# A change to a kernel

A Trainium2 kernel in raw Bass for eight cores. Each change is traced through the code before it is run; then its result is given, and at the end why.

## The inputs

From the reference program:

~~~python
kernel_name = 'mk_seq_postln_d1_jaxref_r4_db0c2b'
~~~

The reference program's inputs, by name, type and shape, before any split over the cores:

~~~text
L0_attn_hidden_states: float32 [2, 2048, 512]
L0_attn_Wq: float32 [512, 512]
L0_attn_bq: float32 [512]
L0_attn_Wk: float32 [256, 512]
L0_attn_bk: float32 [256]
L0_attn_Wv: float32 [256, 512]
L0_attn_bv: float32 [256]
L0_attn_Wo: float32 [512, 512]
L0_attn_bo: float32 [512]
L0_attn_rand_matrix: float32 [16, 32]
L0_ffn_gate_W_packed: int32 [4096, 256]
L0_ffn_gate_scales: float32 [4096, 16]
L0_ffn_up_W_packed: int32 [4096, 256]
L0_ffn_up_scales: float32 [4096, 16]
L0_ffn_down_W_packed: int32 [512, 2048]
L0_ffn_down_scales: float32 [512, 128]
~~~

## The kernel

This version passes the check below. Parts that the changes do not touch are left out, as marked.

~~~python
from contextlib import ExitStack
import concourse.bass as bass
from concourse import mybir
ALU = mybir.AluOpType
ACT = mybir.ActivationFunctionType
AX = mybir.AxisListType
F32 = mybir.dt.float32
F16 = mybir.dt.float16
I32 = mybir.dt.int32
U16 = mybir.dt.uint16
U8 = mybir.dt.uint8
F8 = mybir.dt.float8e5
P = 128
CORES = 8
HID = 512
HEADS = 16
KV_HEADS = 8
GROUP = HEADS // KV_HEADS
D = HID // HEADS
E = D // 2
BATCH = 2
SEQ = 2048
TOKENS = BATCH * SEQ
MLP = 4096
TB = TOKENS // CORES
QUARTERS = SEQ // TB
TT = TB // P
KT = HID // P
KVW = KV_HEADS * D
QKV = HID + 2 * KVW
HALF_HEADS = HEADS // 2
HALF_ROWS = TB // 2
QK_JOBS = (KVW + HID) // P
JOBS_OF = (range(0, 4), range(4, 6))
NORM_HEADS = KV_HEADS + HEADS
FIRST_HEADS = KV_HEADS + HALF_HEADS
UNITS = 2 * TT
CH = 512
CHUNKS = MLP // CH
NT = CH // P
UC = 512
UNIT_KINDS = (("hidden", 0), ("hidden", 1), ("hidden", 2), ("down", 0), ("hidden", 3), ("down", 1))
UPC = len(UNIT_KINDS)
ALL_UNITS = CHUNKS * UPC
UW = 2 * UC
WBUF = UPC * 2 * UW
HALVES = ((0, 0), (0, 1), (1, 0))
W_SCALE = 256.0
X1_SCALE = 1024.0
FFN_SCALE = 256.0
INTER_SCALE = 0.25
G_SCALE = X1_SCALE * FFN_SCALE
FP4_BITS = 2.0 ** 14
LN_EPS = 1e-5
NORM_EPS = 1e-6
TWO_PI = 6.283185307179586
HALF_TURN = 3.1415925
ROUND = 1.5 * 2.0 ** 23
GELU_C = 0.7978845608028654
GELU_A = 0.044715
RSQRT_SEED = float(0x5F3759DF - (2 << 23) - (1 << 31))
WARM_UPS = 10
LATE_WARM_UPS = 4
PAIRS = HALF_HEADS * KV_HEADS
SCORE_SCALE = -2.0 * GROUP / D
SCORE_SHIFT = GROUP * E / D / SCORE_SCALE
O_SCALE = 8.0
ATT_SCALE = SCORE_SCALE / (O_SCALE * W_SCALE)
C_IDENT = 0
C_ONES4 = C_IDENT + P
ONES_AT = FIRST_HEADS - 4
C_SIGN = C_ONES4 + 2 * FIRST_HEADS - 4
C_BIAS = C_SIGN + 1
C_END = C_BIAS + QK_JOBS
S_SUM, S_MEAN, S_SQUARES, S_VAR, S_ROOT, S_STEP, S_DEV, S_VAR64, S_SHIFT, S_EPS, S_LAST, S_LAST_END, S_END = range(0, 52, 4)
BOTH = ((0, HALF_ROWS), (HALF_ROWS, TB))
HALF_TURNS_FROM = 0
FIRST_HALVES = 3
TURNS = ([(0, nt, lo, hi) for lo, hi in BOTH for nt in range(FIRST_HALVES)] + [(0, nt, 0, TB) for nt in range(FIRST_HALVES, NT)] +
         [(c, nt, 0, TB) for c in range(1, CHUNKS - 1) for nt in range(NT)] +
         [(CHUNKS - 1, nt, 0, TB) for nt in range(HALF_TURNS_FROM)] +
         [(CHUNKS - 1, nt, lo, hi) for lo, hi in BOTH for nt in range(HALF_TURNS_FROM, NT)])
LAST = len(TURNS)
def downs_before(turn):
    return sum((hi - lo) // P for _, _, lo, hi in TURNS[:max(turn, 0)])
def downs_of_row(rt):
    if rt >= TT // 2:
        return downs_before(LAST - 2) + 2 * (rt - TT // 2 + 1)
    return downs_before(last_turn(CHUNKS - 1, rt * P)) + rt + 1
def last_turn(chunk, row=None):
    return max(t for t, (c, _, lo, hi) in enumerate(TURNS) if c == chunk and (row is None or lo <= row < hi))
def turn_that_held(turn):
    _, nt, lo, hi = TURNS[turn]
    return max((t for t in range(turn) if TURNS[t][1] == nt and TURNS[t][2] < hi and lo < TURNS[t][3]), default=-1)
def squared_ahead(turn):
    return 0 < turn < LAST and all(hi - lo == TB for _, _, lo, hi in TURNS[turn - 1:turn + 1])
def unit_of(chunk, kind, n):
    return chunk * UPC + UNIT_KINDS.index((kind, n))
def units_of_turn(turn):
    return UNIT_PLAN.get(turn, ())
class Own:
    def __init__(self, eng, sem):
        self.eng, self.sem, self.n = eng, sem, 0
    def tick(self, ins):
        ins.then_inc(self.sem, 1)
        self.n += 1
    def wait(self, but=0):
        self.eng.wait_ge(self.sem, self.n - but)
    def done(self, ins):
        self.tick(ins)
        self.wait()
def build(nc, xblk, x_rows, wqkv_d, wo_d, r_d, consts_d, bv_d, bo_d, table_d, codes_d, scales_d, out):
    with ExitStack() as ctx:
        def sb(name, cols, dt=F32):
            return ctx.enter_context(nc.sbuf_tensor(name, [P, cols], dt))
        def sem(name):
            return ctx.enter_context(nc.semaphore(name))
        def carve(t, off, cols, dt=F32):
            size = 2 if t.dtype == F16 else 4
            nbytes = cols * (2 if dt in (F16, U16) else 4)
            v = t[:, off // size:(off + nbytes) // size]
            return v if t.dtype == dt else v.bitcast(dt)
        WCOLS = QKV // 2
        PART = KT * WCOLS
        ZA = sb("zone_a", HALF_HEADS * KV_HEADS * TT * D)
        ZB = sb("zone_b", QK_JOBS * 3 * TB)
        ZC = sb("zone_c", 2 * 2 * PART, F16)
        ZD = sb("zone_d", 4 * HALF_HEADS * KV_HEADS * E)
        W0 = sb("weights_0", WBUF, F16)
        XT = sb("x_transposed", 2 * KT * TB, F16)
        WO = sb("wo_rows", KT * HID)
        XROWS = sb("rows", TT * HID)
        TAB = sb("rotary_table", 2 * TB)
        ANG = sb("angles", 512 + TT * KV_HEADS * E + HALF_HEADS * E)
        V = sb("values", TT * KVW)
        OT = sb("o_transposed", 2 * KT * P)
        CODES = sb("code_ring", 2 * UC, I32)
        SCL = sb("scale_ring", 2 * UC)
        C8 = sb("codes8", 2 * UC, U8)
        BITS = sb("fp4_bits", 2 * UW, U8)
        SIGN = sb("fp4_sign", UW, U8)
        W32 = sb("weights32", 2 * UW)
        misc_cols = (("cst", C_END), ("rdir", 2 * 4 * E), ("bv", KVW), ("bo", HID), ("norms", TT * NORM_HEADS), ("roots", TB),
                     ("score", UNITS * HALF_HEADS * KV_HEADS), ("stat", S_END), ("biases", QK_JOBS), ("scratch", 1),
                     ("turns", 2 * FIRST_HEADS * E))
        MISC = sb("misc", sum(n for _, n in misc_cols))
        part_of, at = {}, 0
        for name, n in misc_cols:
            part_of[name] = MISC[:, at:at + n]
            at += n
        cst, bv, bo, stat = (part_of[n] for n in ("cst", "bv", "bo", "stat"))
        biases, scratch, turns = (part_of[n] for n in ("biases", "scratch", "turns"))
        rdir = part_of["rdir"]
        roots = part_of["roots"]
        norms = [part_of["norms"][:, lo * TT:hi * TT].rearrange("p (t n) -> p t n", t=TT)
                 for lo, hi in ((0, FIRST_HEADS), (FIRST_HEADS, NORM_HEADS))]
        score = part_of["score"].rearrange("p (u n) -> p u n", u=UNITS)
        ident = cst[:, C_IDENT:C_IDENT + P]
        wraw = carve(ZA, 0, 2 * PART).rearrange("p (c k n) -> p c k n", c=2, k=KT)
        xs = carve(ZA, 8 * PART, KT * TB).rearrange("p (k n) -> p k n", k=KT)
        ring32 = [carve(ZB, 8 * TB * k, 2 * TB) for k in range(QK_JOBS)]
        squares = carve(ZB, QK_JOBS * 8 * TB, QK_JOBS * TB).rearrange("p (s n) -> p s n", s=QK_JOBS)
        prod = [carve(z, 0, HALF_HEADS * KV_HEADS * TT * D).rearrange("p (h g t d) -> p h g t d", h=HALF_HEADS,
                                                                    g=KV_HEADS, t=TT) for z in (ZA, ZB)]
        weights = [W0[:, :], carve(ZA, 0, WBUF, F16), carve(ZB, 0, WBUF, F16)]
        wqkv = ZC[:, :].rearrange("p (c h k n) -> p c h k n", c=2, h=2, k=KT)
        zbuf = carve(ZC, 0, 2 * TB).rearrange("p (b n) -> p b n", b=2)
        gelu = carve(ZC, 8 * TB, 2 * TB).rearrange("p (b n) -> p b n", b=2)
        inter32 = carve(ZC, 16 * TB, 2 * TB).rearrange("p (b n) -> p b n", b=2)
        dif = ZD[:, :].rearrange("p (u n) -> p u n", u=4)
        inter = carve(ZD, 0, NT * 2 * TB, F16).rearrange("p (s h n) -> p s h n", s=NT, h=2)
        xt = XT[:, :].rearrange("p (h k n) -> p h k n", h=2, k=KT)
        wo = WO[:, :].rearrange("p (k n) -> p k n", k=KT)
        rows = XROWS[:, :].rearrange("p (t n) -> p t n", t=TT)
        tab = TAB[:, :].rearrange("p (c n) -> p c n", c=2)
        pool_queries = ANG[:, 512 + TT * KV_HEADS * E:]
        key_angles = ANG[:, 512:512 + TT * KV_HEADS * E].rearrange("p (t n) -> p t n", t=TT)
        wo_halves = carve(ZC, 0, 2 * KT * HID, F16).rearrange("p (h k n) -> p h k n", h=2, k=KT)
        ot = carve(ZC, 4 * KT * HID, 2 * 2 * KT * P, F16).rearrange("p (b h n) -> p b h n", b=2, h=2)
        warm = carve(V, 0, TB, F16)
        val = V[:, :].rearrange("p (t n) -> p t n", t=TT)
        ot32 = OT[:, :].rearrange("p (b n) -> p b n", b=2)
        def heads_of(half):
            return 4 * len(JOBS_OF[half])
        def unit_weights(u, half):
            base = ((u % UPC) * 2 + half) * UW
            return weights[(u // UPC) % 3][:, base:base + UW]
        def hidden_weight(c, m, kt, half, nt):
            base = (kt % 2) * UC + (kt // 2 * 2 + m) * P
            return unit_weights(unit_of(c, "hidden", nt), half)[:, base:base + P]
        def down_weight(c, nt, half):
            return unit_weights(unit_of(c, "down", nt // 2), half)[:, (nt % 2) * UC:(nt % 2 + 1) * UC]
        def two(t, n, cols):
            return t[:, (n % 2) * cols:(n % 2 + 1) * cols]
        def by_nibble(v):
            return v.rearrange("p (n c) -> p n c", n=2)
        bank = [ctx.enter_context(nc.psum_tensor(f"bank{b}", [P, 512], F32))[:, :] for b in range(8)]
        job, value_bank, norm_bank = bank[0:4] + bank[0:2], bank[2:4], bank[6]
        feat = (bank[4:6], bank[7:8])
        score_bank = bank[3]
        row_bank = bank[0:2] + bank[6:8]
        gate, up, down = bank[4:6], bank[2:4], row_bank
        x_loaded = [sem(f"x_loaded_{k}") for k in range(KT)]
        wraw_loaded = [[sem(f"wraw_loaded_{c}_{k}") for k in range(KT)] for c in range(2)]
        constants_loaded, table_loaded = sem("constants_loaded"), sem("table_loaded")
        biases_loaded = sem("out_biases_loaded")
        wo_loaded, rows_loaded, rows_biased = sem("wo_loaded"), sem("rows_loaded"), sem("rows_biased")
        codes_loaded = [sem(f"codes_loaded_{b}") for b in range(2)]
        scales_loaded = [sem(f"scales_loaded_{b}") for b in range(2)]
        zeroed = sem("zeroed")
        x_hi, x_lo = sem("x_hi"), sem("x_lo")
        wqkv_hi, wqkv_lo = sem("wqkv_hi"), sem("wqkv_lo")
        wraw_scaled, wqkv_lo_pool = sem("wraw_scaled"), sem("wqkv_lo_pool")
        prepared = sem("prepared")
        job_ready, rotated = sem("job_ready"), sem("rotated")
        value_ready, value_used = sem("value_ready"), sem("value_used")
        squared = sem("squared")
        norm_summed, norm_ready, norm_turned = sem("norm_summed"), sem("norm_ready"), sem("norm_turned")
        norm_used = sem("norm_inverted")
        feat_ready, feat_used = sem("feat_ready"), sem("feat_used")
        dif_ready, dif_ready_pool, dif_used = sem("dif_ready"), sem("dif_ready_pool"), sem("dif_used")
        pool_angles_ready = sem("pool_angles_ready")
        sin_ready, sin2_ready = sem("sin_ready"), sem("sin2_ready")
        score_ready = sem("score_ready")
        prod_ready, prod_ready_pool = sem("prod_ready"), sem("prod_ready_pool")
        sum_ready = sem("sum_ready")
        ot_kept, ot_lo = sem("ot_kept"), sem("ot_lo")
        wo_scaled, wo_hi, wo_lo = sem("wo_scaled"), sem("wo_hi"), sem("wo_lo")
        att_ready, x1_ready, tr_ready = sem("att_ready"), sem("x1_ready"), sem("tr_ready")
        x1_hi, x1_lo = sem("x1_hi"), sem("x1_lo")
        c8_ready, w32_ready = sem("c8_ready"), sem("w32_ready")
        weight_hi, weight_lo = sem("weight_hi"), sem("weight_lo")
        gate_ready, up_ready = sem("gate_ready"), sem("up_ready")
        gate_squared, z_ready, tanh_ready = sem("gate_squared"), sem("z_ready"), sem("tanh_ready")
        inter_ready, inter_hi, inter_lo = sem("inter_ready"), sem("inter_hi"), sem("inter_lo")
        down_ready = sem("down_ready")
        mean_ready, spread_ready = sem("mean_ready"), sem("spread_ready")
        deviation_ready, x1_shift_ready = sem("deviation_ready"), sem("x1_shift_ready")
        last_moments_ready = sem("last_moments_ready")
        shift_ready, out_ready, out_shifted = sem("shift_ready"), sem("out_ready"), sem("out_shifted")
        out_written = sem("out_written")
        own_sem, own_dq_sem = sem("vector_own"), sem("vector_own_dequant")
        block = ctx.enter_context(nc.Block())
        def ge(eng, semaphore, value):
            if value > 0:
                eng.wait_ge(semaphore, value)
        def stat_of(base, of_rows):
            return stat[:, base + of_rows.start:base + of_rows.stop]
        def raw_score(u):
            if u in POOL_UNITS:
                return score[:, u, :]
            at = DVE_UNITS.index(u)
            return score_bank[:, at * PAIRS:(at + 1) * PAIRS]
        def product_operands(n):
            rt, tt = divmod(n, TT)
            half, quarter = divmod(rt, 2)
            shape = [P, HALF_HEADS // 2, KV_HEADS, D]
            heads = slice(quarter * (HALF_HEADS // 2), (quarter + 1) * (HALF_HEADS // 2))
            return (prod[half][:, heads, :, tt, :],
                    raw_score(half * TT + tt).rearrange("p (h g) -> p h g", g=KV_HEADS)[:, heads, :].unsqueeze(3)
                    .to_broadcast(shape),
                    val[:, tt, :].rearrange("p (g d) -> p g d", d=D).unsqueeze(1).to_broadcast(shape))
        def difference_operands(u, queries):
            shape = [P, HALF_HEADS, KV_HEADS, E]
            return (dif[:, u % 4, :].rearrange("p (h g e) -> p h g e", h=HALF_HEADS, g=KV_HEADS),
                    queries.rearrange("p (h e) -> p h e", e=E).unsqueeze(2).to_broadcast(shape),
                    key_angles[:, u % TT, :].rearrange("p (g e) -> p g e", e=E).unsqueeze(1).to_broadcast(shape))
        def differences_by_vector(below):
            return below - sum(1 for u in POOL_DIFFERENCES if u < below)
        def products_by(pool, below):
            order = [n for step, n in (POOL_ORDER if pool else VECTOR_ORDER) if step == "product"]
            return max(i + 1 for i, n in enumerate(order) if n < below)
        @block.sync
        def _(sp):
            def load_weights(k):
                sp.dma_start(wraw[:, 1, k, :], wqkv_d[1, k]).then_inc(wraw_loaded[1][k], 16)
            for k in range(KT):
                sp.dma_start(xs[:, k, :], xblk[:, k * TB:(k + 1) * TB]).then_inc(x_loaded[k], 16)
            sp.dma_start(cst, consts_d).then_inc(constants_loaded, 16)
            sp.dma_start(rdir, r_d).then_inc(constants_loaded, 16)
            sp.dma_start(TAB[:, :], table_d).then_inc(table_loaded, 16)
            def load_unit(u):
                ge(sp, c8_ready, u - 1)
                sp.dma_start(two(CODES, u, UC), codes_d[u]).then_inc(codes_loaded[u % 2], 16)
                ge(sp, w32_ready, u - 1)
                sp.dma_start(two(SCL, u, UC), scales_d[u]).then_inc(scales_loaded[u % 2], 16)
            load_unit(0)
            for k in range(KT):
                load_weights(k)
            load_unit(1)
            sp.dma_start(bv, bv_d.partition_broadcast(P)).then_inc(biases_loaded, 16)
            sp.dma_start(bo, bo_d.partition_broadcast(P)).then_inc(biases_loaded, 16)
            sp.dma_start(rows, x_rows.rearrange("t p n -> p t n")).then_inc(rows_loaded, 16)
            sp.dma_start(WO[:, :], wo_d).then_inc(wo_loaded, 16)
            for u in range(2, ALL_UNITS):
                load_unit(u)
            for rt in range(TT):
                if rt == TT - 1:
                    sp.wait_ge(out_ready, 1)
                else:
                    sp.wait_ge(out_shifted, rt + 1)
                sp.dma_start(out[rt * P:(rt + 1) * P, :], rows[:, rt, :]).then_inc(out_written, 16)
            sp.wait_ge(out_written, 16 * TT)
        @block.gpsimd
        def _(pool):
            def x_low(k):
                pool.wait_ge(x_hi, k + 1)
                nc.gpsimd.tensor_tensor(xt[:, 1, k, :], xs[:, k, :], xt[:, 0, k, :], ALU.subtract).then_inc(x_lo, 1)
            def weights_low(k):
                pool.wait_ge(wqkv_hi, KT + k + 1)
                nc.gpsimd.tensor_tensor(wqkv[:, 1, 1, k, :], wraw[:, 1, k, :], wqkv[:, 1, 0, k, :],
                                        ALU.subtract).then_inc(wqkv_lo_pool, 1)
            def rows_bias(rt):
                if rt == 0:
                    pool.wait_ge(biases_loaded, 16 * 2)
                    pool.wait_ge(rows_loaded, 16)
                nc.gpsimd.tensor_tensor(rows[:, rt, :], rows[:, rt, :], bo, ALU.add).then_inc(rows_biased, 1)
            for k in range(KT):
                x_low(k)
            for k in range(KT):
                weights_low(k)
            def product(n):
                rt, tt = divmod(n, TT)
                pool.wait_ge(score_ready, POOL_UNITS.index(rt // 2 * TT + tt) + 1)
                pool.wait_ge(value_used, tt // 2 + 1)
                to, scores, values = product_operands(n)
                nc.gpsimd.tensor_tensor(to, scores, values, ALU.mult).then_inc(prod_ready_pool, 1)
            def difference(u):
                pool.wait_ge(pool_angles_ready, POOL_DIFFERENCES.index(u) + 1)
                ge(pool, dif_used, u - 3)
                to, of_queries, of_keys = difference_operands(u, pool_queries)
                nc.gpsimd.tensor_tensor(to, of_queries, of_keys, ALU.subtract).then_inc(dif_ready_pool, 1)
            def wo_low(_):
                pool.wait_ge(wo_hi, 1)
                nc.gpsimd.tensor_tensor(wo_halves[:, 1], wo, wo_halves[:, 0], ALU.subtract).then_inc(wo_lo, 1)
            def turned_low(rt):
                pool.wait_ge(ot_kept, rt + 1)
                nc.gpsimd.tensor_tensor(ot[:, rt % 2, 1, :], ot32[:, rt % 2, :], ot[:, rt % 2, 0, :],
                                        ALU.subtract).then_inc(ot_lo, 1)
            steps = {"wo_low": wo_low, "turned_low": turned_low, "rows_bias": rows_bias, "product": product, "dif": difference}
            for step, n in POOL_ORDER:
                steps[step](n)
        @block.scalar
        def _(act):
            def weights_high(c, k):
                act.wait_ge(wraw_loaded[c][k], 16)
                nc.scalar.activation(wqkv[:, c, 0, k, :], wraw[:, c, k, :], ACT.Copy, scale=W_SCALE).then_inc(wqkv_hi, 1)
            def second_weights_high(k):
                act.wait_ge(wraw_loaded[1][k], 16)
                nc.scalar.activation(wraw[:, 1, k, :], wraw[:, 1, k, :], ACT.Copy, scale=W_SCALE).then_inc(wraw_scaled, 1)
                act.wait_ge(wraw_scaled, k + 1)
                nc.scalar.activation(wqkv[:, 1, 0, k, :], wraw[:, 1, k, :], ACT.Copy).then_inc(wqkv_hi, 1)
            def square(k):
                act.wait_ge(job_ready, k + 1)
                nc.scalar.activation(squares[:, k, :], job[k], ACT.Square, bias=biases[:, k:k + 1]).then_inc(squared, 1)
            def root(half):
                act.wait_ge(norm_summed, half + 1)
                count = heads_of(half)
                nc.scalar.activation(roots[0:count, :], norm_bank[0:count, :], ACT.Sqrt).then_inc(norm_ready, 1)
            def sine(u):
                if u in POOL_DIFFERENCES:
                    act.wait_ge(dif_ready_pool, POOL_DIFFERENCES.index(u) + 1)
                else:
                    act.wait_ge(dif_ready, differences_by_vector(u + 1))
                nc.scalar.activation(dif[:, u % 4, :], dif[:, u % 4, :], ACT.Sin, scale=HALF_TURN).then_inc(sin_ready, 1)
                act.wait_ge(sin_ready, u + 1)
                nc.scalar.activation(dif[:, u % 4, :], dif[:, u % 4, :], ACT.Square).then_inc(sin2_ready, 1)
            def rescore(u):
                act.wait_ge(dif_used, u + 1)
                nc.scalar.activation(score[:, u, :], score[:, u, :], ACT.Copy,
                                     bias=SCORE_SHIFT).then_inc(score_ready, 1)
            def wo_split(k):
                if k == 0:
                    act.wait_ge(wo_loaded, 16)
                    act.wait_ge(value_ready, 2)
                    act.wait_ge(job_ready, QK_JOBS)
                nc.scalar.activation(wo[:, k, :], wo[:, k, :], ACT.Copy, scale=W_SCALE).then_inc(wo_scaled, 1)
                act.wait_ge(wo_scaled, k + 1)
                last = nc.scalar.activation(wo_halves[:, 0, k, :], wo[:, k, :], ACT.Copy)
                if k == KT - 1:
                    last.then_inc(wo_hi, 1)
            def turned(rt):
                act.wait_ge(sum_ready, rt + 1)
                ge(act, att_ready, rt - 1)
                nc.scalar.activation(ot[:, rt % 2, 0, :], row_bank[rt], ACT.Copy, scale=O_SCALE)
                nc.scalar.activation(ot32[:, rt % 2, :], row_bank[rt], ACT.Copy, scale=O_SCALE).then_inc(ot_kept, 1)
            def keep_high(rt):
                act.wait_ge(tr_ready, rt + 1)
                nc.scalar.activation(xt[:, 0, :, rt * P:(rt + 1) * P], row_bank[rt].rearrange("p (k n) -> p k n", k=KT),
                                     ACT.Copy, scale=X1_SCALE).then_inc(x1_hi, 1)
            def narrow(u):
                act.wait_ge(codes_loaded[u % 2], 16 * (u // 2 + 1))
                ge(act, w32_ready, u - 1)
                nc.scalar.activation(two(C8, u, UC),
                                     two(CODES, u, UC).bitcast(U8).rearrange("p (n four) -> p n four", four=4)[:, :, 0],
                                     ACT.Copy).then_inc(c8_ready, 1)
            def weight_high(u):
                act.wait_ge(w32_ready, u + 1)
                chunk = u // UPC
                if u % UPC == 0:
                    if chunk == 1:
                        act.wait_ge(sum_ready, TT // 2)
                    elif chunk == 2:
                        act.wait_ge(sum_ready, TT)
                    elif chunk >= 3:
                        act.wait_ge(down_ready, downs_before(last_turn(chunk - 3) + 1))
                nc.scalar.activation(unit_weights(u, 0), two(W32, u, UW), ACT.Copy).then_inc(weight_hi, 1)
            def gate_square(t):
                _, _, lo, hi = TURNS[t]
                act.wait_ge(gate_ready, t + 1)
                ge(act, inter_ready, t - 1)
                nc.scalar.activation(zbuf[:, t % 2, lo:hi], gate[t % 2][:, lo:hi], ACT.Square,
                                     scale=GELU_A ** 0.5 / G_SCALE).then_inc(gate_squared, 1)
            def tanh(t):
                _, _, lo, hi = TURNS[t]
                act.wait_ge(z_ready, t + 1)
                nc.scalar.activation(zbuf[:, t % 2, lo:hi], zbuf[:, t % 2, lo:hi], ACT.Tanh,
                                     scale=GELU_C / G_SCALE).then_inc(tanh_ready, 1)
            def spread(n):
                norm, rt = divmod(n, TT)
                act.wait_ge(mean_ready, n + 1)
                nc.scalar.activation(row_bank[rt], rows[:, rt, :], ACT.Square, bias=stat[:, S_MEAN + rt:S_MEAN + rt + 1],
                                     accum_out=stat[:, S_SQUARES + rt:S_SQUARES + rt + 1]).then_inc(spread_ready, 1)
            def deviation(of_rows, norm):
                act.wait_ge(spread_ready, norm * TT + of_rows.stop)
                nc.scalar.activation(stat_of(S_DEV, of_rows), stat_of(S_SQUARES, of_rows), ACT.Sqrt,
                                     bias=stat[:, S_EPS:S_EPS + 1], scale=4.0 / HID).then_inc(deviation_ready, 1)
            def last_deviation():
                act.wait_ge(last_moments_ready, 1)
                nc.scalar.activation(stat[:, S_DEV + 3:S_DEV + 4], stat[:, S_LAST + 7:S_LAST + 8], ACT.Sqrt,
                                     bias=stat[:, S_EPS:S_EPS + 1], scale=4.0).then_inc(deviation_ready, 1)
            def standardise_x1(rt):
                act.wait_ge(x1_shift_ready, rt // 2 + 1)
                nc.scalar.activation(rows[:, rt, :], rows[:, rt, :], ACT.Identity, bias=stat[:, S_SHIFT + rt:S_SHIFT + rt + 1],
                                     scale=stat[:, S_ROOT + rt:S_ROOT + rt + 1]).then_inc(x1_ready, 1)
            def standardise(rt):
                act.wait_ge(shift_ready, rt // 2 + 1)
                nc.scalar.activation(rows[:, rt, :], rows[:, rt, :], ACT.Identity, bias=stat[:, S_SHIFT + rt:S_SHIFT + rt + 1],
                                     scale=stat[:, S_ROOT + rt:S_ROOT + rt + 1]).then_inc(out_shifted, 1)
            def table_of(function):
                nc.scalar.activation(stat[:, S_EPS + 1:S_EPS + 2], stat[:, S_EPS:S_EPS + 1], function)
            def inter_high(t):
                _, nt, lo, hi = TURNS[t]
                act.wait_ge(inter_ready, t + 1)
                ge(act, down_ready, downs_before(turn_that_held(t) + 1))
                nc.scalar.activation(inter[:, nt, 0, lo:hi], inter32[:, t % 2, lo:hi], ACT.Copy).then_inc(inter_hi, 1)
            for k in range(KT):
                nc.scalar.dma_start(wraw[:, 0, k, :], wqkv_d[0, k]).then_inc(wraw_loaded[0][k], 16)
            for k in range(KT):
                act.wait_ge(x_loaded[k], 16)
                nc.scalar.activation(xt[:, 0, k, :], xs[:, k, :], ACT.Copy).then_inc(x_hi, 1)
                weights_high(0, k)
            steps = {"square": square, "root": root, "sine": sine, "rescore": rescore, "wo_split": wo_split, "turned": turned,
                     "keep_high": keep_high, "narrow": narrow, "whi": weight_high, "spread": spread, "table": table_of, "deviation": lambda half: deviation(range(2 * half, 2 * half + 2), 0), "x1": standardise_x1,
                     "weights_high": second_weights_high, "prepared": lambda _: act.wait_ge(prepared, 2)}
            for step, n in SCALAR_ORDER:
                steps[step](n)
            for t in range(LAST):
                for step, n in SCALAR_EARLY.get(t, ()):
                    steps[step](n)
                units = units_of_turn(t)
                for u in units:
                    narrow(u)
                if not squared_ahead(t):
                    gate_square(t)
                for step, n in SCALAR_MIDDLE.get(t, ()):
                    steps[step](n)
                for u in units_of_turn(t - 1)[-1:]:
                    weight_high(u)
                tanh(t)
                for step, n in SCALAR_BETWEEN.get(t, ()):
                    steps[step](n)
                if squared_ahead(t + 1):
                    gate_square(t + 1)
                inter_high(t)
                for u in units[:-1]:
                    weight_high(u)
            table_of(ACT.Sqrt)
            for rt in (0, 1):
                standardise(rt)
            spread(TT + 2)
            deviation(range(2, 3), 1)
            last_deviation()
            standardise(2)
        @block.vector
        def _(dve):
            own = Own(dve, own_sem)
            own_dq = Own(dve, own_dq_sem)
            def weights_low(c, k):
                dve.wait_ge(wqkv_hi, c * KT + k + 1)
                nc.vector.scalar_tensor_tensor(wqkv[:, c, 1, k, :], wraw[:, c, k, :], W_SCALE, wqkv[:, c, 0, k, :],
                                               ALU.mult, ALU.subtract).then_inc(wqkv_lo, 1)
            def prepare(_):
                dve.wait_ge(constants_loaded, 16 * 2)
                nc.vector.tensor_scalar(biases, cst[:, C_BIAS:C_END], W_SCALE, None, ALU.mult).then_inc(prepared, 1)
                nc.vector.tensor_scalar(rdir[:, 4 * E:], rdir[:, 4 * E:], cst[:, C_SIGN:C_SIGN + 1], None,
                                        ALU.mult).then_inc(prepared, 1)
                dve.wait_ge(prepared, 2)
            def rotate(k):
                if k == 0:
                    dve.wait_ge(table_loaded, 16)
                dve.wait_ge(squared, k + 1)
                for c in range(2):
                    last = nc.vector.scalar_tensor_tensor(ring32[k][:, c * TB:(c + 1) * TB], job[k], biases[:, k:k + 1],
                                                          tab[:, c, :], ALU.add, ALU.mult)
                last.then_inc(rotated, 1)
            def value(pair):
                if pair == 0:
                    dve.wait_ge(biases_loaded, 16 * 2)
                dve.wait_ge(value_ready, pair + 1)
                nc.vector.scalar_tensor_tensor(
                    val[:, 2 * pair:2 * pair + 2, :], value_bank[pair].rearrange("p (t n) -> p t n", t=2), 1.0 / W_SCALE,
                    bv.unsqueeze(1).to_broadcast([P, 2, KVW]), ALU.mult, ALU.add).then_inc(value_used, 1)
            def norm_inverse(half):
                dve.wait_ge(norm_turned, half + 1)
                r = norms[half]
                own.done(nc.vector.tensor_scalar(
                    r, norm_bank[:, 0:TT * heads_of(half)].rearrange("p (t n) -> p t n", t=TT),
                    NORM_EPS * W_SCALE, TWO_PI, ALU.max, ALU.mult))
                nc.vector.reciprocal(r, r).then_inc(norm_used, 1)
            def normalise(n):
                half, tiles = (0, slice(2 * n, 2 * n + 2)) if n < 2 else (1, slice(0, TT))
                bank_ = feat[half][n % 2]
                count = tiles.stop - tiles.start
                dve.wait_ge(norm_used, half + 1)
                dve.wait_ge(feat_ready, n + 1)
                mine = ANG[:, 0:512] if half == 0 else bank_
                own.done(nc.vector.tensor_tensor(
                    mine.rearrange("p (t h e) -> p t h e", t=count, e=E),
                    bank_.rearrange("p (t h e) -> p t h e", t=count, e=E),
                    norms[half][:, tiles, :].unsqueeze(3).to_broadcast([P, count, heads_of(half), E]), ALU.mult))
                own.done(nc.vector.tensor_scalar(turns, mine, ROUND, None, ALU.add))
                if half == 0:
                    by_tile = [v.rearrange("p (t n) -> p t n", t=count) for v in (turns, mine, bank_)]
                    keys, queries = slice(0, KV_HEADS * E), slice(KV_HEADS * E, FIRST_HEADS * E)
                    own.tick(nc.vector.scalar_tensor_tensor(
                        key_angles[:, tiles, :], by_tile[0][:, :, keys], ROUND, by_tile[1][:, :, keys],
                        ALU.subtract, ALU.subtract))
                    in_bank = count - sum(1 for tt in POOL_DIFFERENCES if tt in range(tiles.start, tiles.stop))
                    own.tick(nc.vector.scalar_tensor_tensor(
                        by_tile[2][:, :in_bank, queries], by_tile[0][:, :in_bank, queries], ROUND,
                        by_tile[1][:, :in_bank, queries], ALU.subtract, ALU.subtract))
                    if in_bank < count:
                        nc.vector.scalar_tensor_tensor(
                            pool_queries, by_tile[0][:, in_bank, queries], ROUND,
                            by_tile[1][:, in_bank, queries], ALU.subtract, ALU.subtract).then_inc(pool_angles_ready, 1)
                else:
                    in_bank = UNITS - 1 - TT
                    by_tile = [v.rearrange("p (t n) -> p t n", t=count) for v in (turns, mine)]
                    own.tick(nc.vector.scalar_tensor_tensor(by_tile[1][:, :in_bank], by_tile[0][:, :in_bank], ROUND,
                                                            by_tile[1][:, :in_bank], ALU.subtract, ALU.subtract))
                    dve.wait_ge(dif_ready_pool, 1)
                    nc.vector.scalar_tensor_tensor(pool_queries, by_tile[0][:, in_bank], ROUND, by_tile[1][:, in_bank],
                                                   ALU.subtract, ALU.subtract).then_inc(pool_angles_ready, 1)
                own.wait()
            def difference(u):
                half, tt = divmod(u, TT)
                ge(dve, dif_used, u - 3)
                if half == 0:
                    queries = feat[0][tt // 2].rearrange("p (t n) -> p t n", t=2)[:, tt % 2, KV_HEADS * E:]
                else:
                    queries = feat[1][0].rearrange("p (t n) -> p t n", t=TT)[:, tt, :]
                to, of_queries, of_keys = difference_operands(u, queries)
                nc.vector.tensor_tensor(to, of_queries, of_keys, ALU.subtract).then_inc(dif_ready, 1)
            def scores(u):
                dve.wait_ge(sin2_ready, u + 1)
                if u == DVE_UNITS[0]:
                    dve.wait_ge(value_used, 2)
                nc.vector.tensor_reduce(raw_score(u), dif[:, u % 4, :].rearrange("p (n e) -> p n e", e=E),
                                        AX.X, ALU.add).then_inc(dif_used, 1)
            def product(n):
                rt, tt = divmod(n, TT)
                dve.wait_ge(dif_used, rt // 2 * TT + tt + 1)
                dve.wait_ge(value_used, tt // 2 + 1)
                to, scores, values = product_operands(n)
                nc.vector.scalar_tensor_tensor(to, scores, SCORE_SHIFT, values, ALU.add, ALU.mult).then_inc(prod_ready, 1)
            def mean(of_rows):
                nc.vector.tensor_scalar(stat_of(S_MEAN, of_rows), stat_of(S_SUM, of_rows), -1.0 / HID, None,
                                        ALU.mult).then_inc(mean_ready, len(of_rows))
            def add_to_rows(rt, psum, scale):
                own.tick(nc.vector.scalar_tensor_tensor(rows[:, rt, :], psum, scale, rows[:, rt, :], ALU.mult, ALU.add,
                                                        accum_out=stat[:, S_SUM + rt:S_SUM + rt + 1]))
            def add_attention(rt):
                dve.wait_ge(rows_biased, rt + 1)
                dve.wait_ge(att_ready, rt + 1)
                add_to_rows(rt, row_bank[rt], ATT_SCALE)
                own.wait()
                mean(range(rt, rt + 1))
            def newton_seed(of_rows, norm):
                squares_, y, t, v4 = [stat_of(base, of_rows) for base in (S_SQUARES, S_ROOT, S_STEP, S_VAR)]
                dve.wait_ge(spread_ready, norm * TT + of_rows.stop)
                own.done(nc.vector.tensor_scalar(v4, squares_, 4.0 / HID, 4.0 * LN_EPS, ALU.mult, ALU.add))
                own.tick(nc.vector.tensor_scalar(t.bitcast(I32), v4.bitcast(I32), 1, None, ALU.logical_shift_right))
                own.tick(nc.vector.tensor_scalar(stat_of(S_DEV, of_rows), squares_, 16.0 / HID, 16.0 * LN_EPS, ALU.mult, ALU.add))
                own.wait(but=1)
                own.tick(nc.vector.tensor_scalar(y.bitcast(I32), t.bitcast(I32), -1.0, RSQRT_SEED, ALU.mult, ALU.add))
                own.tick(nc.vector.tensor_scalar(stat_of(S_VAR64, of_rows), squares_, 64.0 / HID, 64.0 * LN_EPS, ALU.mult, ALU.add))
            def newton_step(of_rows, v):
                own.wait()
                for rt in of_rows:
                    y, t = stat[:, S_ROOT + rt:S_ROOT + rt + 1], stat[:, S_STEP + rt:S_STEP + rt + 1]
                    own.tick(nc.vector.tensor_scalar(t, y, y, stat[:, v + rt:v + rt + 1], ALU.mult, ALU.mult))
                for rt in of_rows:
                    y, t = stat[:, S_ROOT + rt:S_ROOT + rt + 1], stat[:, S_STEP + rt:S_STEP + rt + 1]
                    own.wait(but=len(of_rows) - 1)
                    own.tick(nc.vector.scalar_tensor_tensor(y, t, -3.0, y, ALU.add, ALU.mult))
            def variance(of_rows, norm):
                dve.wait_ge(spread_ready, norm * TT + of_rows.stop)
                own.tick(nc.vector.tensor_scalar(stat_of(S_VAR, of_rows), stat_of(S_SQUARES, of_rows), -4.0 / HID, -4.0 * LN_EPS,
                                                 ALU.mult, ALU.add))
            def refined_root(of_rows, deviations):
                y, t, v4, dev = [stat_of(base, of_rows) for base in (S_ROOT, S_STEP, S_VAR, S_DEV)]
                dve.wait_ge(deviation_ready, deviations)
                own.done(nc.vector.reciprocal(y, dev))
                if len(of_rows) == 1:
                    own.done(nc.vector.tensor_scalar(t, y, y, v4, ALU.mult, ALU.mult))
                else:
                    own.done(nc.vector.tensor_tensor(t, y, y, ALU.mult))
                    own.done(nc.vector.tensor_tensor(t, t, v4, ALU.mult))
                own.done(nc.vector.scalar_tensor_tensor(y, t, 3.0, y, ALU.add, ALU.mult))
            def shift(of_rows):
                return nc.vector.tensor_tensor(stat_of(S_SHIFT, of_rows), stat_of(S_MEAN, of_rows), stat_of(S_ROOT, of_rows),
                                               ALU.mult)
            def first_norm(half):
                of_rows = range(2 * half, 2 * half + 2)
                variance(of_rows, 0)
                refined_root(of_rows, half + 1)
                shift(of_rows).then_inc(x1_shift_ready, 1)
            def add_ffn(of_rows):
                for rt in of_rows:
                    dve.wait_ge(down_ready, downs_of_row(rt))
                    add_to_rows(rt, down[rt], 1.0 / (INTER_SCALE * FFN_SCALE))
                own.wait()
                mean(of_rows)
# ... lines 635 to 669 left out
            def keep_low(rt):
                dve.wait_ge(x1_hi, rt + 1)
                nc.vector.scalar_tensor_tensor(
                    xt[:, 1, :, rt * P:(rt + 1) * P], row_bank[rt].rearrange("p (k n) -> p k n", k=KT), X1_SCALE,
                    xt[:, 0, :, rt * P:(rt + 1) * P], ALU.mult, ALU.subtract).then_inc(x1_lo, 1)
# ... lines 675 to 690 left out
            def rescale(u):
                own_dq.wait()
                dve.wait_ge(scales_loaded[u % 2], 16 * (u // 2 + 1))
                ge(dve, weight_lo, u - 1)
                nc.vector.scalar_tensor_tensor(
                    by_nibble(two(W32, u, UW)), by_nibble(two(BITS, u, UW).bitcast(F8)), FP4_BITS * FFN_SCALE,
                    two(SCL, u, UC).unsqueeze(1).to_broadcast([P, 2, UC]), ALU.mult, ALU.mult).then_inc(w32_ready, 1)
            def dequantise(u):
                decode(u)
                rescale(u)
            def weight_low(u):
                dve.wait_ge(weight_hi, u + 1)
                nc.vector.tensor_tensor(unit_weights(u, 1), two(W32, u, UW), unit_weights(u, 0),
                                        ALU.subtract).then_inc(weight_lo, 1)
            def inter_low(t):
                _, nt, lo, hi = TURNS[t]
                dve.wait_ge(inter_hi, t + 1)
                nc.vector.tensor_tensor(inter[:, nt, 1, lo:hi], inter32[:, t % 2, lo:hi], inter[:, nt, 0, lo:hi],
                                        ALU.subtract).then_inc(inter_lo, 1)
# ... lines 710 to 755 left out
            def warm_up(_):
                pe.wait_ge(zeroed, 1)
                for n in range(WARM_UPS + LATE_WARM_UPS):
                    if n == WARM_UPS:
                        pe.wait_ge(x_loaded[0], 16)
                    nc.tensor.matmul(bank[7], warm[:, 0:P], warm, start=True, stop=True)
# ... lines 762 to 788 left out
            def project_values(pair):
                if pair == 0:
                    pe.wait_ge(wqkv_lo_pool, KT)
                for t in range(2):
                    tile = (2 * pair + t) * P
                    for kt in range(KT):
                        for a, b in HALVES:
                            last = nc.tensor.matmul(value_bank[pair][:, t * KVW:(t + 1) * KVW], xt[:, a, kt, tile:tile + P],
                                                    wqkv[:, 1, b, kt, WCOLS - KVW:],
                                                    start=(kt == 0 and a + b == 0), stop=(kt == KT - 1 and a == 1))
                last.then_inc(value_ready, 1)
            def sum_squares(half):
                if half == 1:
                    pe.wait_ge(norm_used, 1)
                for s in JOBS_OF[half]:
                    pe.wait_ge(squared, s + 1)
                    at = C_ONES4 + ONES_AT - 4 * (s - JOBS_OF[half].start)
                    last = nc.tensor.matmul(norm_bank[0:heads_of(half), :], cst[:, at:at + heads_of(half)],
                                            squares[:, s, :], start=s == JOBS_OF[half].start,
                                            stop=s == JOBS_OF[half].stop - 1)
                last.then_inc(norm_summed, 1)
            def turn_norms(half):
                pe.wait_ge(norm_ready, half + 1)
                count = heads_of(half)
                for tt in range(TT):
                    last = nc.tensor.transpose(norm_bank[:, tt * count:(tt + 1) * count],
                                               roots[0:count, tt * P:(tt + 1) * P], ident[0:count, 0:count])
                last.then_inc(norm_turned, 1)
# ... lines 817 to 851 left out
            def keep_warm(_):
                pe.wait_ge(wo_hi, 1)
                pe.wait_ge(dif_ready, differences_by_vector(UNITS))
                for _ in range(WARM_UPS):
                    nc.tensor.matmul(bank[4], wo_halves[:, 0, 0, 0:P], wo_halves[:, 0, 1, :], start=True, stop=True)
            def project_o(rt):
                if rt == 0:
                    pe.wait_ge(wo_lo, 1)
                pe.wait_ge(ot_kept, rt + 1)
                for a, h in HALVES:
                    if a == 1:
                        pe.wait_ge(ot_lo, rt + 1)
                    for kt in range(KT):
                        last = nc.tensor.matmul(row_bank[rt], ot[:, rt % 2, a, kt * P:(kt + 1) * P], wo_halves[:, h, kt, :],
                                                start=(kt == 0 and a + h == 0), stop=(kt == KT - 1 and a == 1))
                last.then_inc(att_ready, 1)
            def turn_x1(rt):
                pe.wait_ge(x1_ready, rt + 1)
                for kt in range(KT):
                    lo = (kt // 2) * 2 * P + kt % 2
                    last = nc.tensor.transpose(row_bank[rt][:, kt * P:(kt + 1) * P], rows[:, rt, lo:lo + 2 * P - 1:2], ident)
                last.then_inc(tr_ready, 1)
            def hidden(ps, m, t):
                c, nt, lo, hi = TURNS[t]
                for kt in range(KT):
                    for a, h in HALVES:
                        last = nc.tensor.matmul(ps[:, lo:hi], hidden_weight(c, m, kt, a, nt), xt[:, h, kt, lo:hi],
                                                start=(kt == 0 and a + h == 0), stop=(kt == KT - 1 and a == 1))
                return last
            def down_product(t, of_rows=None):
                c, nt, lo, hi = TURNS[t]
                pe.wait_ge(weight_lo, unit_of(c, "down", nt // 2) + 1)
                pe.wait_ge(inter_lo, t + 1)
                for rt in of_rows or range(lo // P, hi // P):
                    for a, h in HALVES:
                        last = nc.tensor.matmul(down[rt], inter[:, nt, a, rt * P:(rt + 1) * P], down_weight(c, nt, h),
                                                start=(c == 0 and nt == 0 and a + h == 0),
                                                stop=(c == CHUNKS - 1 and nt == NT - 1 and a == 1))
                    last.then_inc(down_ready, 1)
# ... lines 891 to 915 left out
POOL_UNITS = (0, 1, 2, 4, 5)
DVE_UNITS = tuple(u for u in range(UNITS) if u not in POOL_UNITS)
POOL_DIFFERENCES = (3, 7)
POOL_ORDER = ([("rows_bias", rt) for rt in range(TT)] + [("dif", 3), ("product", 0), ("product", 1), ("product", 4), ("product", 5),
              ("product", 2), ("product", 6), ("wo_low", 0), ("dif", 7), ("product", 8), ("turned_low", 0), ("product", 9),
              ("turned_low", 1), ("product", 12), ("product", 13), ("turned_low", 2), ("turned_low", 3)])
SCALAR_ORDER = ([("prepared", 0), ("narrow", 0), ("square", 0), ("square", 1), ("square", 2), ("square", 3),
# ... lines 923 to 929 left out
SCALAR_EARLY = {}
SCALAR_MIDDLE = {0: [("spread", 3), ("deviation", 1)]}
SCALAR_BETWEEN = {0: [("x1", 2), ("x1", 3)], 1: [("keep_high", 2), ("keep_high", 3)], LAST - 2: [("spread", 4), ("spread", 5)]}
VECTOR_ORDER = ([("weights_low_0", k) for k in range(KT)] + [("prepare", 0), ("dq", 0)] +
# ... lines 934 to 941 left out
VECTOR_EARLY = {2: [("keep_low", 2), ("keep_low", 3)], LAST - 2: [("add_ffn", 0)], LAST - 1: [("seed", 0)],
                LAST: [("step", S_VAR), ("shift", 0), ("last_rows", 0)]}
VECTOR_BETWEEN = {LAST - 1: [("step", S_VAR64)]}
VECTOR_LATE = {LAST - 1: [("step", S_DEV)]}
TENSOR_ORDER = ([("warm", 0), ("heads", 0), ("norms", 0), ("directions", 0), ("turn_norms", 0), ("directions", 1),
# ... lines 947 to 949 left out
TENSOR_EARLY = {}
TENSOR_BETWEEN = {1: [("turn_x1", 2), ("turn_x1", 3)]}
FIRST_UNITS = 4
UNIT_PLAN = {}
for _turn in range(LAST):
    _next = FIRST_UNITS + sum(len(v) for v in UNIT_PLAN.values())
    _count = 2 if _turn >= NT + FIRST_HALVES and (_turn % 2 == 1 or _turn == 3 * CHUNKS) else 0 if _turn < 2 else 1
    UNIT_PLAN[_turn] = tuple(range(_next, min(_next + _count, ALL_UNITS)))
ROW_SHAPE = (BATCH, TT, HEADS // TT, QUARTERS, SEQ // HEADS // QUARTERS, HID)
def by_token(a):
    n = a.shape[-1]
    return a.reshape(-1, TB // 16, 4, TT, n).transpose(0, 3, 2, 1, 4).reshape(-1, TB, n)
def host_constants():
# ... lines 963 to 972 left out
    tab = np.tile(tab.transpose(1, 3, 0, 2), (1, 4, 1, 1)).reshape(QUARTERS, P, 2 * TB)
    return c, tab
def kernel(**inputs):
# ... lines 976 to 1017 left out
    args = [nc.dram_tensor(k, in_maps[0][k].shape, mybir.dt.from_np(in_maps[0][k].dtype), kind="ExternalInput").ap()
            for k in names]
    out = nc.dram_tensor("out", (TB, HID), F32, kind="ExternalOutput").ap()
# ... lines 1021 to 1026 left out
~~~

## The check

Each version is built for the chip and then run in the instruction-level simulator with its race detector on. The run must end, and the outputs must be finite and agree with the reference within bounds. A version can fail by a data race, a semaphore race, a deadlock, NaN or inf, wrong values, a read of memory that it has not written, or a refusal by the build. The simulator fills memory that was never written with NaN and refuses most reads of bytes that still belong to an earlier tile.

## Change 1, to the kernel above

~~~diff
--- before.py
+++ after.py
@@ -75,7 +75,7 @@
 S_SUM, S_MEAN, S_SQUARES, S_VAR, S_ROOT, S_STEP, S_DEV, S_VAR64, S_SHIFT, S_EPS, S_LAST, S_LAST_END, S_END = range(0, 52, 4)
 BOTH = ((0, HALF_ROWS), (HALF_ROWS, TB))
 HALF_TURNS_FROM = 0
-FIRST_HALVES = 3
+FIRST_HALVES = 2
 TURNS = ([(0, nt, lo, hi) for lo, hi in BOTH for nt in range(FIRST_HALVES)] + [(0, nt, 0, TB) for nt in range(FIRST_HALVES, NT)] +
          [(c, nt, 0, TB) for c in range(1, CHUNKS - 1) for nt in range(NT)] +
          [(CHUNKS - 1, nt, 0, TB) for nt in range(HALF_TURNS_FROM)] +
~~~

### Trace

1. The diff has one hunk: `FIRST_HALVES` goes from 3 to 2. It alters `TURNS`, `LAST`, every `downs_before` and `turn_that_held` result, `squared_ahead`, and the threshold in `UNIT_PLAN`. The buffers behind these include `zbuf`, `inter`, the gate/up banks 2 to 5, the down banks 0, 1, 6, 7 and the three weight rings. Semaphores reached include `gate_ready`, `weight_hi`, `weight_lo`, `down_ready` and `x1_lo`.

2. `TURNS` by hand. Chunk 0 was 6 half turns plus 1 full turn, 7 in all. Now it is turns 0, 1 on columns 0:256, turns 2, 3 on 256:512, then full turns 4 and 5, 6 in all. Chunks 1 to 6 take 24 turns, 6 to 29; chunk c starts at 4c+2 where it started at 4c+3. The last chunk has 8 halves, 30 to 37. `LAST` is 38 instead of 39. Coverage is still complete: each (chunk, nt) visits all 512 columns.

3. Are the x1 rows for the second half ready? Turn 2 is now the first that reads `xt` columns 256:512. The tables name `turn_x1` at 1, scalar `keep_high` at 1, and vector `keep_low` in `VECTOR_EARLY[2]`. Scalar runs `keep_high` before its turn 2, and the name "early" puts `keep_low` at the head of vector turn 2. Whether the tensor loop places `turn_x1` before gate 2 and waits on `x1_lo` there lies in omitted lines. This place stays open.

4. `UNIT_PLAN`. The threshold `NT + FIRST_HALVES` goes from 7 to 6, but turn 6 is even and not 24, so its count remains 1. Hence the first trips are unchanged: turn 2 → unit 4, 3 → 5, 4 → 6, 5 → 7, 6 → 8, 7 → (9, 10), 8 → 11, 9 → (12, 13), 10 → 14. The supply keeps its turn numbers while the demand from chunk 1 onward moves one turn earlier.

5. Chunk 1 demand. Turn 6 uses hidden 0 = unit 6. It is narrowed in scalar turn 4, and `for u in units_of_turn(t - 1)[-1:]` makes its `weight_high` in turn 5 before `gate_square(6)`. Turn 7 uses unit 7, made in turn 6's middle. Turn 8 uses unit 8, made in turn 7 before `gate_square(8)`. Turn 9 uses hidden 3 = unit 10, the last of turn 7's pair, made in turn 8 before `gate_square(9)`. On the scalar queue these four have the required order.

6. The down weights of chunk 1: `down_product(6)` waits for `weight_lo` 10, so for unit 9. `weight_high(9)` falls under `units[:-1]` at the end of scalar turn 7, behind `gate_square(8)`. If the tensor queue puts down 6 ahead of gate 8 this is a cycle; if downs lag by two turns it is not. The loop is omitted, so nothing is concluded.

7. Chunk 2 demand. Turn 10 is (2, 0, 0, 512), whose gate product reads `unit_of(2, "hidden", 0)` = 12. Unit 12 is the first of turn 9's pair (12, 13). Its high half is therefore written by `for u in units[:-1]: weight_high(u)`, the final lines of scalar turn 9. Before them in that iteration stands `if squared_ahead(t + 1): gate_square(t + 1)`. Turns 9 and 10 are both full, so `squared_ahead(10)` is true, and the queue meets `act.wait_ge(gate_ready, 11)` first.

8. Can `gate_ready` reach 11 without unit 12? Gate 10 multiplies `hidden_weight(2, m, kt, a, 0)`, both halves of unit 12 in `weights[2]`. The low half comes from `weight_low(12)`, which waits `dve.wait_ge(weight_hi, 13)`. The 13th `weight_hi` is the scalar instruction behind the blocked wait. The Trainium skill's overview gives each engine its own instruction stream and program counter, so this stream cannot step past its wait.

9. Does the tensor side really wait for the unit? `hidden` itself has no wait, and the loop is omitted. But the working version needs an ordering between the weight writes and these reads, and `down_product` prints the matching form on `weight_lo`. Were that ordering absent, gate 10 would read unwritten or unordered weights instead.

10. Did the old numbering have the same cycle? There chunk 2 began at turn 11; `gate_square(11)` sat in scalar turn 10, after `weight_high(12)` at the end of turn 9. The lost turn consumes exactly that slack. The shape recurs at chunk 4: turn 18, unit 24, planned at turn 17 as (24, 25).

11. Weighing: places 3 and 6 are possible earlier stops, both also of the waiting kind. The cycle at turns 9 and 10 holds on every schedule: scalar waits for gate 10, gate 10 for the weights of unit 12, those for a later scalar instruction. The forecast is a deadlock; the lesser alternative is a race, if no wait guards the hidden weights.

Verdict before the run: it deadlocks (chance of passing: 4 in 100).

### Result

The version deadlocked.

~~~text
DeadlockException: Deadlock detected!
simulate(): machine quiescent with 6 timeline(s) still parked — deadlock:
  Core 0: DVE waits for ACT, ACT waits for PE, PE waits for DVE.
  Core 0: DVE is stuck at I-1493 (TensorTensor, kernel.py:708): inter_hi (Sem171) is 9 and must be >= 10. ACT I-627 (Activation, kernel.py:446) would add 1, but comes 3 instructions after I-623, where ACT is stuck; 28 more instructions would add to it.
  Core 0: ACT is stuck at I-623 (EventSemaphore, just before kernel.py:412): gate_ready (Sem165) is 10 and must be >= 11. PE I-3188 (Matmult, kernel.py:878) would add 1, but comes 12 instructions after I-3176, where PE is stuck; 27 more instructions would add to it.
  Core 0: PE is stuck at I-3176 (EventSemaphore, just before kernel.py:878): weight_lo (Sem164) is 12 and must be >= 13. DVE I-1503 (TensorTensor, kernel.py:703) would add 1, but comes 7 instructions after I-1493, where DVE is stuck; 35 more instructions would add to it.
  Core 0: PL is stuck at I-4299 (EventSemaphore, just after kernel.py:338): barrier_Pool_Activation_PE_DVE_SP_gather (Sem96) is 0 and must be >= 4. ACT I-4290 (Drain, just after kernel.py:438) would add 1, but comes 263 instructions after I-623, where ACT is stuck; 3 more instructions would add to it.
  Core 0: SP is stuck at I-126 (DMACopy, kernel.py:286): w32_ready (Sem162) is 13 and must be >= 14. DVE I-1507 (TensorScalarPtr, kernel.py:695) would add 1, but comes 9 instructions after I-1493, where DVE is stuck; 34 more instructions would add to it.
~~~

## Trying a fix

Steps 7, 8 and 10 found it: ACT at `gate_ready` >= 11 is `gate_square(10)`, PE at `weight_lo` >= 13 needs unit 12, DVE at `inter_hi` >= 10 is `inter_low(9)`. `UNIT_PLAN` must move one turn earlier throughout: its start, its pair parity and `3 * CHUNKS`.

~~~diff
--- before.py
+++ after.py
@@ -954,5 +954,5 @@
 for _turn in range(LAST):
     _next = FIRST_UNITS + sum(len(v) for v in UNIT_PLAN.values())
-    _count = 2 if _turn >= NT + FIRST_HALVES and (_turn % 2 == 1 or _turn == 3 * CHUNKS) else 0 if _turn < 2 else 1
+    _count = 2 if _turn >= NT + FIRST_HALVES and (_turn % 2 == 0 or _turn == 3 * CHUNKS - 1) else 0 if _turn < 1 else 1
     UNIT_PLAN[_turn] = tuple(range(_next, min(_next + _count, ALL_UNITS)))
 ROW_SHAPE = (BATCH, TT, HEADS // TT, QUARTERS, SEQ // HEADS // QUARTERS, HID)
~~~

Turn 1 now takes unit 4, turn 6 takes (9, 10) and turn 8 takes (12, 13), so `weight_high(12)` ends scalar turn 8, ahead of `gate_square(10)` in turn 9. Unit 42 falls to turn 27, before gate 30, and unit 47 to turn 30. From chunk 1 on this is the working plan shifted by one. The remaining risks are unit 4 in turn 1 beside the x1 work and a fixed turn number in left-out lines. Chance of passing: 85 in 100.

The patched version passed the check.

The run confirms the shifted plan under the check; it was not run on a chip. The patch cures the fault and keeps `FIRST_HALVES = 2`. It gives up the old start of unit 4, which now falls in turn 1. The cause says "must move one turn earlier throughout: its start, its pair parity and `3 * CHUNKS`". No run tested the three parts apart. By the printed scalar order, even parity alone already puts `weight_high(12)` in turn 9 before `gate_square(10)`, so "throughout" is not shown to be needed. The reported ring also needs `weight_low(12)` to leave its place behind `inter_low(9)` on DVE; the vector loop that orders them is left out, so that part rests on the passing run.

## Why change 1 failed

A wait must not precede, on its own queue, the instruction its increment depends on. The rule is from the code and the message. Before the change, the seventh turn of chunk 0 kept `weight_high(12)` one scalar turn ahead of the look-ahead wait for chunk 2's first gate. A chip would hang too, since the Trainium skill's architecture page gives each engine its own instruction stream and program counter.

The trace in hindsight. The forecast was right, and steps 7 and 8 decided it. Step 8 closes the ring through `weight_low(12)`; the message finds DVE stopped earlier, at `inter_low(9)`, behind the same scalar wait, so the cause is unchanged.

Step 1 overstates one thing: not every `downs_before` and `turn_that_held` result changes. `downs_before(1)` is 2 and `turn_that_held(0)` is -1 in both versions. Nothing in the forecast rests on it.

Steps 3, 6 and 9 touched the left-out tensor loop. The result settles them for this run: gates up to turn 9 completed, so steps 3 and 6 were no earlier stop, and PE does wait on `weight_lo` before gate 10. Step 10's further cycle at turn 18 was not reached. The step names chunk 4 and misses chunk 3, where the shape recurs first: turn 14 needs unit 18, planned at turn 13 as (18, 19). In the patched version chunks 3 and 4 still start at turns 14 and 18, but units 18 and 24 are planned at turns 12 and 16, so it lacks both cycles.

To carry over. When a constant shifts a turn list but the table that supplies weights keeps its turn numbers, recompute for each unit which turn first reads it and which turn writes it, and whether each instruction that the write depends on stands before or after a wait, on its own queue, that needs that read. The first unit of chunk 2 is where it failed here.
